# Starting values of the flow-control semaphores, and the completion signal of the edge-scatter phase, in a two-network graph kernel with hand-written synchronisation

A Trainium2 kernel in raw Bass, reviewed for correctness before it was run.

## The reference

~~~python
import numpy as np
import jax
import jax.numpy as jnp
def _softmax(x, axis=-1):
    return jax.nn.softmax(x, axis=axis)
def _gelu(x):
    return jax.nn.gelu(x, approximate=True)
def _silu(x):
    return jax.nn.silu(x)
def _sigmoid(x):
    return jax.nn.sigmoid(x)
def _layernorm(x, axis=-1, eps=1e-05):
    m = jnp.mean(x, axis=axis, keepdims=True)
    v = jnp.var(x, axis=axis, keepdims=True)
    return (x - m) / jnp.sqrt(v + eps)
def _scatter_add(tgt, idx, src, axis=0):
    return tgt.at[idx].add(src)
def _segment_sum(src, seg, n):
    return jax.ops.segment_sum(src, seg, n)
kernel_name = 'mk_gnn_resnorm_d2_gnn_r16_fe7fdb'
def setup_inputs(seed: int=0):
    np.random.seed(seed)
    _w = jnp.asarray
    def _rec_inputs():
        import jax
        import jax.numpy as jnp
        _gk = jax.random.key(seed)
        x = -0.0003713 + 1 * jax.random.normal(jax.random.fold_in(_gk, 1), (6250, 128), jnp.float32)
        src = jax.random.randint(jax.random.fold_in(_gk, 2), (200000,), 0, 6250, jnp.int32)
        dst = jax.random.randint(jax.random.fold_in(_gk, 3), (200000,), 0, 6250, jnp.int32)
        _o = jnp.argsort(dst, stable=True)
        src = src[_o]
        dst = dst[_o]
        edge_weight = jax.random.uniform(jax.random.fold_in(_gk, 12), (200000,), jnp.float32, 0.0, 0.999999)
        return (x, src, dst, edge_weight)
    x, src, dst, edge_weight = _rec_inputs()
    def _L0_gnn_setup():
        import jax, jax.numpy as jnp
        import numpy as np
        N = 6250
        E = 100000
        H = 128
        L = 3
        def _gru_cell(m, h, w_ih, w_hh, b_ih, b_hh):
            gi = m @ w_ih.T + b_ih
            gh = h @ w_hh.T + b_hh
            i_r, i_z, i_n = jnp.split(gi, 3, axis=-1)
            h_r, h_z, h_n = jnp.split(gh, 3, axis=-1)
            r = jax.nn.sigmoid(i_r + h_r)
            zg = jax.nn.sigmoid(i_z + h_z)
            n = jnp.tanh(i_n + r * h_n)
            return (1.0 - zg) * n + zg * h
        key = jax.random.key(seed)
        ks = jax.random.split(key, 8)
        z = jax.random.normal(ks[0], (N, H), dtype=jnp.float32)
        edge_index = jax.random.randint(ks[1], (2, E), 0, N, dtype=jnp.int64)
        edge_weight = jax.random.uniform(ks[2], (E,), dtype=jnp.float32)
        s = 1.0 / np.sqrt(H)
        weight = jax.random.uniform(ks[3], (L, H, H), minval=-s, maxval=s, dtype=jnp.float32)
        w_ih = jax.random.uniform(ks[4], (3 * H, H), minval=-s, maxval=s, dtype=jnp.float32)
        w_hh = jax.random.uniform(ks[5], (3 * H, H), minval=-s, maxval=s, dtype=jnp.float32)
        b_ih = jax.random.uniform(ks[6], (3 * H,), minval=-s, maxval=s, dtype=jnp.float32)
        b_hh = jax.random.uniform(ks[7], (3 * H,), minval=-s, maxval=s, dtype=jnp.float32)
        return {'z': z, 'edge_weight': edge_weight, 'weight': weight, 'w_ih': w_ih, 'w_hh': w_hh, 'b_ih': b_ih, 'b_hh': b_hh, 'edge_index': edge_index}
    _L0_gnn_all = _L0_gnn_setup()
    _L0_gnn_in = {k: v for k, v in _L0_gnn_all.items() if k in ('weight', 'w_ih', 'w_hh', 'b_ih', 'b_hh')}
    del _L0_gnn_all
    def _L1_gnn_setup():
        import jax, jax.numpy as jnp
        import numpy as np
        N_NODES = 6250
        N_EDGES = 100000
        D = 128
        NUM_LAYERS = 3
        def _gin_layer(x, src, dst, W, b):
            agg = jax.ops.segment_sum(x[src], dst, num_segments=N_NODES)
            h = (x + agg) @ W.T + b
            return jax.nn.relu(h)
        key = jax.random.key(seed)
        ks = jax.random.split(key, 2 + 2 * NUM_LAYERS)
        x = jax.random.normal(ks[0], (N_NODES, D), dtype=jnp.float32)
        edge_index = jax.random.randint(ks[1], (2, N_EDGES), 0, N_NODES, dtype=jnp.int64)
        scale = 1.0 / np.sqrt(D)
        inp = {'x': x, 'edge_index': edge_index}
        for i in range(NUM_LAYERS):
            inp[f'W{i}'] = jax.random.uniform(ks[2 + 2 * i], (D, D), dtype=jnp.float32, minval=-scale, maxval=scale)
            inp[f'b{i}'] = jax.random.uniform(ks[3 + 2 * i], (D,), dtype=jnp.float32, minval=-scale, maxval=scale)
        return inp
    _L1_gnn_all = _L1_gnn_setup()
    _L1_gnn_in = {k: v for k, v in _L1_gnn_all.items() if k in ('W0', 'b0', 'W1', 'b1', 'W2', 'b2')}
    del _L1_gnn_all
    return {'x': x, 'src': src, 'dst': dst, 'edge_weight': edge_weight, 'L0_gnn_weight': _L0_gnn_in['weight'], 'L0_gnn_w_ih': _L0_gnn_in['w_ih'], 'L0_gnn_w_hh': _L0_gnn_in['w_hh'], 'L0_gnn_b_ih': _L0_gnn_in['b_ih'], 'L0_gnn_b_hh': _L0_gnn_in['b_hh'], 'L1_gnn_W0': _L1_gnn_in['W0'], 'L1_gnn_b0': _L1_gnn_in['b0'], 'L1_gnn_W1': _L1_gnn_in['W1'], 'L1_gnn_b1': _L1_gnn_in['b1'], 'L1_gnn_W2': _L1_gnn_in['W2'], 'L1_gnn_b2': _L1_gnn_in['b2']}
def reference(x, src, dst, edge_weight, L0_gnn_weight, L0_gnn_w_ih, L0_gnn_w_hh, L0_gnn_b_ih, L0_gnn_b_hh, L1_gnn_W0, L1_gnn_b0, L1_gnn_W1, L1_gnn_b1, L1_gnn_W2, L1_gnn_b2):
    import jax
    import jax.numpy as jnp
    def _L0_gnn_ref(z, edge_weight, weight, w_ih, w_hh, b_ih, b_hh, edge_index):
        import jax, jax.numpy as jnp
        import numpy as np
        N = 6250
        E = 100000
        H = 128
        L = 3
        def _gru_cell(m, h, w_ih, w_hh, b_ih, b_hh):
            gi = m @ w_ih.T + b_ih
            gh = h @ w_hh.T + b_hh
            i_r, i_z, i_n = jnp.split(gi, 3, axis=-1)
            h_r, h_z, h_n = jnp.split(gh, 3, axis=-1)
            r = jax.nn.sigmoid(i_r + h_r)
            zg = jax.nn.sigmoid(i_z + h_z)
            n = jnp.tanh(i_n + r * h_n)
            return (1.0 - zg) * n + zg * h
        src = edge_index[0]
        dst = edge_index[1]
        x = z
        for l in range(L):
            m = x @ weight[l]
            msg = m[src] * edge_weight[:, None]
            agg = jax.ops.segment_sum(msg, dst, num_segments=N)
            x = _gru_cell(agg, x, w_ih, w_hh, b_ih, b_hh)
        return x
    def _L1_gnn_ref(x, edge_index, W0, b0, W1, b1, W2, b2):
        import jax, jax.numpy as jnp
        import numpy as np
        N_NODES = 6250
        N_EDGES = 100000
        D = 128
        NUM_LAYERS = 3
        def _gin_layer(x, src, dst, W, b):
            agg = jax.ops.segment_sum(x[src], dst, num_segments=N_NODES)
            h = (x + agg) @ W.T + b
            return jax.nn.relu(h)
        src, dst = (edge_index[0], edge_index[1])
        for W, b in ((W0, b0), (W1, b1), (W2, b2)):
            x = _gin_layer(x, src, dst, W, b)
        return x
    edge_index = jnp.stack([src, dst])
    x = _layernorm(x + _L0_gnn_ref(x, edge_weight, L0_gnn_weight, L0_gnn_w_ih, L0_gnn_w_hh, L0_gnn_b_ih, L0_gnn_b_hh, edge_index), axis=-1)
    x = _layernorm(x + _L1_gnn_ref(x, edge_index, L1_gnn_W0, L1_gnn_b0, L1_gnn_W1, L1_gnn_b1, L1_gnn_W2, L1_gnn_b2), axis=-1)
    return x
_drawn_inputs = setup_inputs
def setup_inputs(seed=0):
    import zlib
    import numpy as np
    out = dict(_drawn_inputs(seed))
    spreads = {}
    factors = {'L1_gnn_b0': 3.709, 'L1_gnn_b1': 34.591, 'L1_gnn_b2': 200.0}
    for name, (base, spread) in spreads.items():
        noise = np.random.default_rng([zlib.crc32(name.encode()), seed]).standard_normal(out[name].shape)
        drawn = base * np.exp(spread * noise) if base else spread * noise
        out[name] = jnp.asarray(drawn.astype(out[name].dtype))
    for name, factor in factors.items():
        out[name] = (out[name] * factor).astype(out[name].dtype)
    return out
~~~

## The kernel before

This version passed the check below.

~~~python
from contextlib import ExitStack
import concourse.bass as bass
from concourse import mybir
F32 = mybir.dt.float32
I32 = mybir.dt.int32
ALU = mybir.AluOpType
ACT = mybir.ActivationFunctionType
P = 128
N_NODES = 6250
N_EDGES = 200000
N_LAYERS = 3
EPS = 1e-5
TILES = -(-N_NODES // P)
NODES = TILES * P
FULL = N_NODES // P
TAIL = N_NODES - FULL * P
GROUPS = 14
GW = NODES // GROUPS
SUB = GW // 2
STRIPS = NODES // SUB
SLABS = 7
SH = TILES // SLABS
ROW = TILES * SUB
SIZE = STRIPS * P * ROW
EB = 125
BLOCKS = N_EDGES // EB
CHUNK = 4
CHUNKS = [(c, min(CHUNK, TILES - c)) for c in range(0, TILES, CHUNK)]
NC = len(CHUNKS)
def gnn_program(nc, x, src, dst, edge_weight, gnn_w, w_ih, w_hh, b_ih, b_hh,
                W0, b0, W1, b1, W2, b2, out):
    ctx = ExitStack()
    with ctx:
        def sb(name, shape, dt=F32):
            return ctx.enter_context(nc.sbuf_tensor(name, shape, dt))
        def sem(name):
            return ctx.enter_context(nc.semaphore(name))
        adj_w = nc.dram_tensor("adj_w", [SIZE + P], F32).ap()
        adj_c = nc.dram_tensor("adj_c", [SIZE + P], F32).ap()
        def strips(adj):
            return adj[0:SIZE].rearrange("(u p h c) -> p u h c", p=P, h=TILES, c=SUB)
        xT = sb("xT", [P, NODES])
        resT = sb("resT", [P, NODES])
        Y = sb("Y", [P, TILES, P])
        ring = sb("ring", [P, SLABS, 2, SH, SUB])
        ident = sb("ident", [P, P])
        aggS = sb("aggS", [P, 2, GW])
        r_t = sb("r_t", [P, GW])
        z_t = sb("z_t", [P, GW])
        t_t = sb("t_t", [P, GW])
        n_t = sb("n_t", [P, GW])
        w_raw = sb("w_raw", [P, 9, P])
        wT = sb("wT", [P, 9, P])
        gw = sb("gw", [P, N_LAYERS, P])
        wcur = sb("wcur", [P, P])
        bih = sb("bih", [P, 3])
        bhh = sb("bhh", [P, 3])
        brz = sb("brz", [P, 2])
        bg = sb("bg", [P, 3])
        bcur = sb("bcur", [P, 1])
        eps_t = sb("eps_t", [P, 1])
        stats = sb("stats", [P, CHUNK, 6])
        mv = sb("mv", [P, 2, CHUNK, 2])
        std = sb("std", [P, 2, CHUNK])
        rstd = sb("rstd", [P, 2, CHUNK])
        src_c = sb("src_c", [EB, 1], I32)
        dst_c = sb("dst_c", [EB, 1], I32)
        src_r = sb("src_r", [EB, EB], I32)
        dst_r = sb("dst_r", [EB, EB], I32)
        w_r = sb("w_r", [EB, EB])
        same = sb("same", [EB, EB])
        both = sb("both", [EB, EB])
        junk = sb("junk", [EB, EB])
        earlier = sb("earlier", [EB, EB])
        thresholds = sb("thresholds", [EB, STRIPS - 1])
        tjunk = sb("tjunk", [EB, STRIPS - 1])
        row_id = sb("row_id", [EB, 1])
        w_sum = sb("w_sum", [EB, 1])
        count = sb("count", [EB, 1])
        n_before = sb("n_before", [EB, 1])
        lo_i = sb("lo_i", [EB, 1], I32)
        hi_i = sb("hi_i", [EB, 1], I32)
        scal = sb("scal", [EB, 8])
        part_i = sb("part_i", [EB, 2], I32)
        cell = sb("cell", [EB, 1], I32)
        ps = ctx.enter_context(nc.psum_tensor("ps", [P, 8, 512], F32))
        s_const = sem("s_const")
        s_in = sem("s_in")
        s_zfill = sem("s_zfill")
        s_zero = sem("s_zero")
        s_ld = [sem(f"s_ld{i}") for i in range(5)]
        s_bv = sem("s_bv")
        s_scw = sem("s_scw")
        s_scc = sem("s_scc")
        s_slab = [sem(f"s_slab{s}") for s in range(SLABS)]
        s_used = sem("s_used")
        s_setp = sem("s_setp")
        s_setv = sem("s_setv")
        s_yp = sem("s_yp")
        s_ye = sem("s_ye")
        s_agg = sem("s_agg")
        s_evac = sem("s_evac")
        s_gate = sem("s_gate")
        s_rz = sem("s_rz")
        s_gv = sem("s_gv")
        s_n = sem("s_n")
        s_cur = sem("s_cur")
        s_lnv = sem("s_lnv")
        s_lnp = sem("s_lnp")
        s_lna = sem("s_lna")
        s_lnb = sem("s_lnb")
        s_lnc = sem("s_lnc")
        s_lnd = sem("s_lnd")
        s_out = sem("s_out")
        s_mark_dve = sem("s_mark_dve")
        s_mark_pool = sem("s_mark_pool")
        s_mark_pe = sem("s_mark_pe")
        GV = 5
        BV = 19
        N_IN = 17
        N_CONST = 7
        FREE = 1
        LN_STEPS = sum(1 + 3 * n + 1 for _, n in CHUNKS)
        SET0 = 1
        SET_ALL = SET0 + NC + 3 + 1
        LN_TAIL = []
        total = 0
        for _, n in CHUNKS:
            total += 3 * n + 1
            LN_TAIL.append(total)
        ring_flat = ring[:, :, :, :, :].rearrange("p s u h c -> p (s u h c)")
        def tile_cols(t, n=1):
            return slice(t * P, (t + n) * P)
        block = ctx.enter_context(nc.Block())
        @block.sync
        def _(sp):
            sp.wait_ge(s_setv, 1)
            sp.dma_start(Y[:, 0:FULL, :], x[0:FULL * P, :].rearrange("(t p) f -> p t f", p=P)).then_inc(s_in, 16)
            sp.dma_start(Y[0:TAIL, FULL, :], x[FULL * P:N_NODES, :]).then_inc(s_in, 16)
            sp.dma_start(w_raw[:, 0:3, :], w_ih.rearrange("(c p) f -> p c f", p=P)).then_inc(s_in, 16)
            sp.dma_start(w_raw[:, 3:6, :], w_hh.rearrange("(c p) f -> p c f", p=P)).then_inc(s_in, 16)
            for k, w in enumerate((W0, W1, W2)):
                sp.dma_start(w_raw[:, 6 + k, :], w).then_inc(s_in, 16)
            sp.dma_start(gw[:, :, :], gnn_w.rearrange("l i o -> i l o")).then_inc(s_in, 16)
            sp.wait_ge(s_zfill, 1)
            for adj in (adj_w, adj_c):
                for u in range(STRIPS):
                    sp.dma_start(adj[u * P * ROW:(u + 1) * P * ROW].rearrange("(p e) -> p e", p=P),
                                 ring_flat[:, 0:ROW]).then_inc(s_zero, 16)
            with sp.Fori(0, BLOCKS) as b:
                edges = bass.ds(b * EB, EB)
                sp.wait_ge(s_bv, BV * b)
                cols = [(src_c, src), (dst_c, dst)]
                for k, (t, a) in enumerate(cols):
                    sp.dma_start(t[:, :], a[edges].rearrange("(p o) -> p o", o=1)).then_inc(s_ld[k], 16)
                for k, (t, a) in enumerate(((src_r, src), (dst_r, dst), (w_r, edge_weight))):
                    sp.dma_start(t[:, :], a[edges].rearrange("(o e) -> o e", o=1).to_broadcast([EB, EB]))\
                      .then_inc(s_ld[2 + k], 16)
            sp.wait_ge(s_scw, 16 * BLOCKS)
            sp.wait_ge(s_scc, 16 * BLOCKS)
            def slabs(adj, g, n):
                for s in range(SLABS):
                    sp.wait_ge(s_used, SLABS * n + s + 1)
                    sp.dma_start(ring[:, s, :, :, :],
                                 strips(adj)[:, bass.ds(2 * g, 2), s * SH:(s + 1) * SH, :]).then_inc(s_slab[s], 16)
            for net, adj in enumerate((adj_w, adj_c)):
                with sp.Fori(0, N_LAYERS) as l:
                    with sp.Fori(0, GROUPS) as g:
                        slabs(adj, g, (net * N_LAYERS + l) * GROUPS + g)
            sp.wait_ge(s_lnv, LN_STEPS * 2)
            sp.dma_start(out[0:FULL * P, :].rearrange("(t p) f -> p t f", p=P), Y[:, 0:FULL, :]).then_inc(s_out, 16)
            sp.dma_start(out[FULL * P:N_NODES, :], Y[0:TAIL, FULL, :]).then_inc(s_out, 16)
            sp.wait_ge(s_out, 32)
        @block.gpsimd
        def _(pool):
            pool.memset(ident[:, :], 0.0).then_inc(s_const, 1)
            pool.memset(earlier[:, :], 1.0).then_inc(s_const, 1)
            pool.wait_ge(s_const, 2)
            pool.affine_select(out=ident[:, :], in_=ident[:, :], compare_op=ALU.not_equal, fill=1.0,
                               base=0, pattern=[[-1, P]], channel_multiplier=1).then_inc(s_const, 1)
            pool.affine_select(out=earlier[:, :], in_=earlier[:, :], compare_op=ALU.is_gt, fill=0.0,
                               base=0, pattern=[[-1, EB]], channel_multiplier=1).then_inc(s_const, 1)
            pool.iota(thresholds[:, :], pattern=[[SUB, STRIPS - 1]], base=SUB, channel_multiplier=0,
                      allow_small_or_imprecise_dtypes=True).then_inc(s_const, 1)
            pool.iota(row_id[:, :], pattern=[[0, 1]], base=0, channel_multiplier=1,
                      allow_small_or_imprecise_dtypes=True).then_inc(s_const, 1)
            pool.memset(eps_t[:, :], EPS).then_inc(s_const, 1)
            pool.wait_ge(s_zero, 16 * 2 * STRIPS)
            with pool.Fori(0, BLOCKS) as b:
                pool.wait_ge(s_bv, BV * (b + 1))
                pool.sem_inc(s_mark_pool, 1)
                for adj, val, s in ((adj_w, w_sum, s_scw), (adj_c, count, s_scc)):
                    pool.indirect_dma_start(out=adj.rearrange("(e o) -> e o", o=1),
                                            out_offset=bass.IndirectOffsetOnAxis(ap=cell[:, 0:1], axis=0),
                                            in_=val[:, :], in_offset=None, compute_op=ALU.add).then_inc(s, 16)
                pool.wait_ge(s_scw, 16 * (b + 1))
                pool.wait_ge(s_scc, 16 * (b + 1))
        @block.tensor
        def _(pe):
            pe.sem_inc(s_used, SLABS)
            pe.sem_inc(s_evac, FREE)
            pe.sem_inc(s_gate, FREE)
            pe.wait_ge(s_const, N_CONST)
            pe.wait_ge(s_in, 16 * N_IN)
            for j, (c, n) in enumerate(CHUNKS):
                if j >= 2:
                    pe.wait_ge(s_setv, SET0 + j - 1)
                for k in range(n):
                    mm = pe.transpose(ps[:, 6 + j % 2, k * P:(k + 1) * P], Y[:, c + k, :], ident[:, :])
                mm.then_inc(s_setp, 1)
            for j in range(9):
                mm = pe.transpose(ps[:, j // 4, (j % 4) * P:(j % 4 + 1) * P], w_raw[:, j, :], ident[:, :])
            mm.then_inc(s_setp, 1)
            pe.wait_ge(s_setv, SET_ALL)
            def node_major(layer, w):
                for j, (c, n) in enumerate(CHUNKS):
                    pe.wait_ge(s_ye, NC * layer + max(j - 1, 0))
                    for k in range(n):
                        mm = pe.matmul(ps[:, 6 + j % 2, k * P:(k + 1) * P], xT[:, tile_cols(c + k)], w,
                                       start=True, stop=True)
                    mm.then_inc(s_yp, 1)
                pe.wait_ge(s_ye, NC * layer + NC)
                pe.sem_inc(s_mark_pe, 1)
            def aggregate(n, bank, last=True):
                pe.wait_ge(s_evac, n)
                for s in range(SLABS):
                    pe.wait_ge(s_slab[s], 16 * (n + 1))
                    for k in range(SH):
                        h = s * SH + k
                        mm = pe.matmul(ps[:, bank, 0:GW], Y[:, h, :], ring[:, s, :, k, :],
                                       start=(h == 0), stop=(last and h == TILES - 1))
                    mm.then_inc(s_used, 1)
            def gates(n, par, g):
                xg = xT[:, bass.ds(g * GW, GW)]
                pe.wait_ge(s_evac, FREE + n + 1)
                pe.wait_ge(s_rz, 2 * n)
                pe.wait_ge(s_gv, GV * n)
                for bank, c in ((2, 0), (3, 1)):
                    pe.matmul(ps[:, bank, 0:GW], wT[:, c, :], aggS[:, par, :], start=True, stop=False)
                    pe.matmul(ps[:, bank, 0:GW], wT[:, 3 + c, :], xg, start=False, stop=True)
                pe.matmul(ps[:, 4, 0:GW], wT[:, 2, :], aggS[:, par, :], start=True, stop=True)
                pe.matmul(ps[:, 5, 0:GW], wT[:, 5, :], xg, start=True, stop=True).then_inc(s_gate, 1)
            with pe.Fori(0, N_LAYERS) as l:
                n0 = l * GROUPS
                pe.wait_ge(s_gv, GV * n0)
                node_major(l, gw[:, bass.ds(l, 1), :].rearrange("p o f -> p (o f)"))
                aggregate(n0, 0)
                with pe.Fori(0, GROUPS // 2 - 1) as i:
                    n = n0 + 2 * i
                    aggregate(n + 1, 1)
                    gates(n, 0, 2 * i)
                    aggregate(n + 2, 0)
                    gates(n + 1, 1, 2 * i + 1)
                aggregate(n0 + GROUPS - 1, 1)
                gates(n0 + GROUPS - 2, 0, GROUPS - 2)
                gates(n0 + GROUPS - 1, 1, GROUPS - 1)
            def ln_forward(which):
                for j, (c, n) in enumerate(CHUNKS):
                    pe.wait_ge(s_lnv, which * LN_STEPS + NC + (LN_TAIL[j - 2] if j >= 2 else 0))
                    for k in range(n):
                        mm = pe.transpose(ps[:, 6 + j % 2, k * P:(k + 1) * P], xT[:, tile_cols(c + k)], ident[:, :])
                    mm.then_inc(s_lnp, 1)
            ln_forward(0)
            for j, (c, n) in enumerate(CHUNKS):
                pe.wait_ge(s_lnv, NC + LN_TAIL[j])
                if j >= 2:
                    pe.wait_ge(s_lnc, j - 1)
                    pe.wait_ge(s_lnd, j - 1)
                for k in range(n):
                    mm = pe.transpose(ps[:, 4 + j % 2, k * P:(k + 1) * P], Y[:, c + k, :], ident[:, :])
                mm.then_inc(s_lnb, 1)
            pe.wait_ge(s_lnc, NC)
            with pe.Fori(0, N_LAYERS) as l:
                n0 = (N_LAYERS + l) * GROUPS
                pe.wait_ge(s_evac, FREE + n0)
                pe.wait_ge(s_cur, 2 * (l + 1))
                node_major(N_LAYERS + l, wcur[:, :])
                with pe.Fori(0, GROUPS // 2) as i:
                    for par in range(2):
                        n = n0 + 2 * i + par
                        aggregate(n, par, last=False)
                        pe.matmul(ps[:, par, 0:GW], wcur[:, :], xT[:, bass.ds((2 * i + par) * GW, GW)],
                                  start=False, stop=True).then_inc(s_agg, 1)
            pe.wait_ge(s_evac, FREE + 2 * N_LAYERS * GROUPS)
            ln_forward(1)
        @block.scalar
        def _(act):
            for t, b in ((bih, b_ih), (bhh, b_hh)):
                for c in range(3):
                    act.dma_start(t[:, c:c + 1], b[c * P:(c + 1) * P].rearrange("(p o) -> p o", o=1))\
                       .then_inc(s_in, 16)
            for k, b in enumerate((b0, b1, b2)):
                act.dma_start(bg[:, k:k + 1], b.rearrange("(p o) -> p o", o=1)).then_inc(s_in, 16)
            def evac(n, par):
                act.wait_ge(s_used, SLABS * (n + 2))
                act.wait_ge(s_gate, n)
                act.activation(aggS[:, par, :], ps[:, par, 0:GW], ACT.Copy).then_inc(s_evac, 1)
            def update(n):
                act.wait_ge(s_gate, FREE + n + 1)
                act.wait_ge(s_gv, GV * n)
                act.activation(r_t[:, :], ps[:, 2, 0:GW], ACT.Sigmoid, bias=brz[:, 0:1]).then_inc(s_rz, 1)
                act.activation(z_t[:, :], ps[:, 3, 0:GW], ACT.Sigmoid, bias=brz[:, 1:2]).then_inc(s_rz, 1)
                act.wait_ge(s_gv, GV * n + 2)
                act.activation(n_t[:, :], t_t[:, :], ACT.Tanh).then_inc(s_n, 1)
            act.wait_ge(s_setv, SET_ALL)
            with act.Fori(0, N_LAYERS) as l:
                n0 = l * GROUPS
                evac(n0, 0)
                with act.Fori(0, GROUPS // 2 - 1) as i:
                    n = n0 + 2 * i
                    evac(n + 1, 1)
                    update(n)
                    evac(n + 2, 0)
                    update(n + 1)
                evac(n0 + GROUPS - 1, 1)
                update(n0 + GROUPS - 2)
                update(n0 + GROUPS - 1)
            def ln_std(which):
                done = 0
                for j, (c, n) in enumerate(CHUNKS):
                    act.wait_ge(s_lnv, which * LN_STEPS + NC + (LN_TAIL[j - 1] if j else 0) + 2 * n)
                    act.activation(std[:, j % 2, 0:n], mv[:, j % 2, 0:n, 1:2].rearrange("p t o -> p (t o)"), ACT.Sqrt,
                                   bias=eps_t[:, 0:1]).then_inc(s_lna, 1)
            ln_std(0)
            for j, (c, n) in enumerate(CHUNKS):
                act.wait_ge(s_lnc, j + 1)
                act.activation(resT[:, tile_cols(c, n)], ps[:, 4 + j % 2, 0:n * P], ACT.Copy).then_inc(s_lnd, 1)
            with act.Fori(0, N_LAYERS) as l:
                act.wait_ge(s_cur, 2 * (l + 1))
                with act.Fori(0, GROUPS // 2) as i:
                    for par in range(2):
                        g = 2 * i + par
                        act.wait_ge(s_agg, l * GROUPS + g + 1)
                        act.activation(xT[:, bass.ds(g * GW, GW)], ps[:, par, 0:GW], ACT.Relu, bias=bcur[:, 0:1])\
                           .then_inc(s_evac, 1)
            ln_std(1)
        @block.vector
        def _(dve):
            dve.memset(Y[:, FULL, :], 0.0).then_inc(s_setv, 1)
            dve.memset(ring_flat[:, 0:ROW], 0.0).then_inc(s_zfill, 1)
            for j, (c, n) in enumerate(CHUNKS):
                dve.wait_ge(s_setp, j + 1)
                dve.tensor_copy(xT[:, tile_cols(c, n)], ps[:, 6 + j % 2, 0:n * P]).then_inc(s_setv, 1)
            dve.wait_ge(s_setp, NC + 1)
            for j in range(3):
                n = min(4, 9 - 4 * j)
                dve.tensor_copy(wT[:, 4 * j:4 * j + n, :], ps[:, j, 0:n * P].rearrange("p (c f) -> p c f", f=P))\
                   .then_inc(s_setv, 1)
            dve.tensor_tensor(brz[:, :], bih[:, 0:2], bhh[:, 0:2], ALU.add).then_inc(s_setv, 1)
            dve.wait_ge(s_setv, SET_ALL)
            dve.tensor_copy(resT[:, :], xT[:, :]).then_inc(s_setv, 1)
            dve.wait_ge(s_setv, SET_ALL + 1)
            dve.wait_ge(s_const, N_CONST)
            with dve.Fori(0, BLOCKS) as b:
                for s in s_ld:
                    dve.wait_ge(s, 16 * (b + 1))
                dve.wait_ge(s_scw, 16 * b)
                dve.wait_ge(s_scc, 16 * b)
                done = [0]
                def step(ins):
                    done[0] += 1
                    ins.then_inc(s_bv, 1)
                    if done[0] < BV:
                        dve.wait_ge(s_bv, BV * b + done[0])
                strip, major, minor, col, rep, keep, m1, m2 = (scal[:, i:i + 1] for i in range(8))
                step(dve.tensor_scalar(same[:, :], src_r[:, :], src_c[:, 0:1], None, ALU.is_equal))
                step(dve.scalar_tensor_tensor(out=both[:, :], in0=dst_r[:, :], scalar=dst_c[:, 0:1], in1=same[:, :],
                                              op0=ALU.is_equal, op1=ALU.mult))
                for other, acc in ((w_r, w_sum), (both, count), (earlier, n_before)):
                    step(dve.tensor_tensor_reduce(junk[:, :], both[:, :], other[:, :], 1.0, 0.0, ALU.mult, ALU.add,
                                                  acc[:, :]))
                step(dve.tensor_scalar(lo_i[:, :], src_c[:, :], P - 1, None, ALU.bitwise_and))
                step(dve.tensor_scalar(hi_i[:, :], src_c[:, :], 7, None, ALU.logical_shift_right))
                step(dve.tensor_scalar(m1, dst_c[:, :], 1.0, None, ALU.mult))
                step(dve.tensor_scalar(tjunk[:, :], thresholds[:, :], m1, 0.0, ALU.is_le, ALU.add,
                                       accum_out=strip))
                step(dve.scalar_tensor_tensor(out=major, in0=strip, scalar=float(P), in1=lo_i[:, :],
                                              op0=ALU.mult, op1=ALU.add))
                step(dve.scalar_tensor_tensor(out=col, in0=strip, scalar=float(-SUB), in1=dst_c[:, :],
                                              op0=ALU.mult, op1=ALU.add))
                step(dve.scalar_tensor_tensor(out=minor, in0=hi_i[:, :], scalar=float(SUB), in1=col,
                                              op0=ALU.mult, op1=ALU.add))
                step(dve.tensor_scalar(rep, n_before[:, :], 0.0, None, ALU.is_gt))
                step(dve.tensor_scalar(keep, n_before[:, :], 0.0, None, ALU.is_equal))
                step(dve.tensor_scalar(m1, major, float(ROW), keep, ALU.mult, ALU.mult))
                step(dve.scalar_tensor_tensor(out=part_i[:, 0:1], in0=rep, scalar=float(SIZE), in1=m1,
                                              op0=ALU.mult, op1=ALU.add))
                step(dve.tensor_scalar(m2, minor, keep, None, ALU.mult))
                step(dve.scalar_tensor_tensor(out=part_i[:, 1:2], in0=rep, scalar=row_id[:, 0:1], in1=m2,
                                              op0=ALU.mult, op1=ALU.add))
                dve.sem_inc(s_mark_dve, 1)
                step(dve.tensor_tensor(cell[:, :], part_i[:, 0:1], part_i[:, 1:2], ALU.add))
                assert done[0] == BV
            def take_node_major(layer):
                for j, (c, n) in enumerate(CHUNKS):
                    dve.wait_ge(s_yp, NC * layer + j + 1)
                    dve.tensor_copy(Y[:, c:c + n, :], ps[:, 6 + j % 2, 0:n * P].rearrange("p (c f) -> p c f", f=P))\
                       .then_inc(s_ye, 1)
            with dve.Fori(0, N_LAYERS) as l:
                take_node_major(l)
                with dve.Fori(0, GROUPS) as g:
                    n = l * GROUPS + g
                    xg = xT[:, bass.ds(g * GW, GW)]
                    dve.wait_ge(s_gate, FREE + n + 1)
                    dve.wait_ge(s_n, n)
                    dve.wait_ge(s_rz, 2 * n + 1)
                    dve.scalar_tensor_tensor(out=t_t[:, :], in0=ps[:, 5, 0:GW], scalar=bhh[:, 2:3], in1=r_t[:, :],
                                             op0=ALU.add, op1=ALU.mult).then_inc(s_gv, 1)
                    dve.wait_ge(s_gv, GV * n + 1)
                    dve.scalar_tensor_tensor(out=t_t[:, :], in0=ps[:, 4, 0:GW], scalar=bih[:, 2:3], in1=t_t[:, :],
                                             op0=ALU.add, op1=ALU.add).then_inc(s_gv, 1)
                    dve.wait_ge(s_n, n + 1)
                    dve.tensor_tensor(xg, xg, n_t[:, :], ALU.subtract).then_inc(s_gv, 1)
                    dve.wait_ge(s_gv, GV * n + 3)
                    dve.wait_ge(s_rz, 2 * n + 2)
                    dve.tensor_tensor(xg, xg, z_t[:, :], ALU.mult).then_inc(s_gv, 1)
                    dve.wait_ge(s_gv, GV * n + 4)
                    dve.tensor_tensor(xg, xg, n_t[:, :], ALU.add).then_inc(s_gv, 1)
            def layer_norm(which):
                v0 = which * LN_STEPS
                for j, (c, n) in enumerate(CHUNKS):
                    dve.tensor_tensor(xT[:, tile_cols(c, n)], xT[:, tile_cols(c, n)], resT[:, tile_cols(c, n)],
                                      ALU.add).then_inc(s_lnv, 1)
                v = v0 + NC
                for j, (c, n) in enumerate(CHUNKS):
                    dve.wait_ge(s_lnp, which * NC + j + 1)
                    node = ps[:, 6 + j % 2, 0:n * P].rearrange("p (t f) -> p t f", f=P)
                    for k in range(n):
                        dve.bn_stats(stats[:, k, :], node[:, k, :]).then_inc(s_lnv, 1)
                    dve.wait_ge(s_lnv, v + n)
                    for k in range(n):
                        dve.bn_aggr(mv[:, j % 2, k, :], stats[:, k, :]).then_inc(s_lnv, 1)
                    dve.wait_ge(s_lna, which * NC + j + 1)
                    dve.reciprocal(rstd[:, j % 2, 0:n], std[:, j % 2, 0:n]).then_inc(s_lnv, 1)
                    dve.wait_ge(s_lnv, v + 2 * n + 1)
                    for k in range(n):
                        dve.tensor_scalar(Y[:, c + k, :], node[:, k, :], mv[:, j % 2, k, 0:1],
                                          rstd[:, j % 2, k:k + 1], ALU.subtract, ALU.mult).then_inc(s_lnv, 1)
                    v += 3 * n + 1
            dve.wait_ge(s_gv, GV * N_LAYERS * GROUPS)
            layer_norm(0)
            for j, (c, n) in enumerate(CHUNKS):
                dve.wait_ge(s_lnb, j + 1)
                dve.tensor_copy(xT[:, tile_cols(c, n)], ps[:, 4 + j % 2, 0:n * P]).then_inc(s_lnc, 1)
            with dve.Fori(0, N_LAYERS) as l:
                dve.wait_ge(s_evac, FREE + (N_LAYERS + l) * GROUPS)
                dve.tensor_copy(wcur[:, :], wT[:, bass.ds(6 + l, 1), :].rearrange("p o f -> p (o f)")).then_inc(s_cur, 1)
                dve.tensor_copy(bcur[:, :], bg[:, bass.ds(l, 1)]).then_inc(s_cur, 1)
                take_node_major(N_LAYERS + l)
            dve.wait_ge(s_evac, FREE + 2 * N_LAYERS * GROUPS)
            dve.wait_ge(s_lnd, NC)
            layer_norm(1)
_INS = ['x', 'src', 'dst', 'edge_weight', 'L0_gnn_weight', 'L0_gnn_w_ih', 'L0_gnn_w_hh', 'L0_gnn_b_ih', 'L0_gnn_b_hh',
        'L1_gnn_W0', 'L1_gnn_b0', 'L1_gnn_W1', 'L1_gnn_b1', 'L1_gnn_W2', 'L1_gnn_b2']
def kernel(**inputs):
    import numpy as _np
    import concourse.bacc as _bacc
    from concourse import mybir as _mybir
    from concourse.bass_utils import run_bass_kernel_spmd as _run
    nc = _bacc.Bacc("TRN2", target_bir_lowering=False, num_devices=1)
    arrays, args = {}, []
    for name in _INS:
        a = _np.ascontiguousarray(inputs[name])
        arrays[f"in_{name}"] = a
        args.append(nc.dram_tensor(f"in_{name}", a.shape, _mybir.dt.from_np(a.dtype), kind="ExternalInput").ap())
    args.append(nc.dram_tensor("out_0", (N_NODES, P), _mybir.dt.float32, kind="ExternalOutput").ap())
    gnn_program(nc, *args)
    r = _run(nc, [arrays], core_ids=[0])
    return r.results[0]["out_0"]
~~~

## The change

The change makes every flow-control wait ask for a positive count, so that no first trip waits for a value of zero. The tensor queue raises `s_gv`, `s_rz`, `s_n`, `s_ye`, `s_bv` and `s_scattered` to `START` when it begins, and every wait on them is raised by the same amount; `FREE` becomes 2 and the two waits written as bare `n` become `n + 1`. A new semaphore, `s_scattered`, is raised by the Pool queue once both accumulating DMAs of a block have landed. The loader and the Vector engine wait on it in place of `s_scw` and `s_scc`.

~~~diff
--- before.py
+++ after.py
@@ -91,8 +91,9 @@
         s_ld = [sem(f"s_ld{i}") for i in range(5)]
         s_bv = sem("s_bv")
         s_scw = sem("s_scw")
         s_scc = sem("s_scc")
+        s_scattered = sem("s_scattered")
         s_slab = [sem(f"s_slab{s}") for s in range(SLABS)]
         s_used = sem("s_used")
         s_setp = sem("s_setp")
         s_setv = sem("s_setv")
@@ -118,9 +119,10 @@
         GV = 5
         BV = 19
         N_IN = 17
         N_CONST = 7
-        FREE = 1
+        START = 1
+        FREE = 2
         LN_STEPS = sum(1 + 3 * n + 1 for _, n in CHUNKS)
         SET0 = 1
         SET_ALL = SET0 + NC + 3 + 1
         LN_TAIL = []
@@ -148,17 +150,16 @@
                     sp.dma_start(adj[u * P * ROW:(u + 1) * P * ROW].rearrange("(p e) -> p e", p=P),
                                  ring_flat[:, 0:ROW]).then_inc(s_zero, 16)
             with sp.Fori(0, BLOCKS) as b:
                 edges = bass.ds(b * EB, EB)
-                sp.wait_ge(s_bv, BV * b)
+                sp.wait_ge(s_bv, START + BV * b)
                 cols = [(src_c, src), (dst_c, dst)]
                 for k, (t, a) in enumerate(cols):
                     sp.dma_start(t[:, :], a[edges].rearrange("(p o) -> p o", o=1)).then_inc(s_ld[k], 16)
                 for k, (t, a) in enumerate(((src_r, src), (dst_r, dst), (w_r, edge_weight))):
                     sp.dma_start(t[:, :], a[edges].rearrange("(o e) -> o e", o=1).to_broadcast([EB, EB]))\
                       .then_inc(s_ld[2 + k], 16)
-            sp.wait_ge(s_scw, 16 * BLOCKS)
-            sp.wait_ge(s_scc, 16 * BLOCKS)
+            sp.wait_ge(s_scattered, START + BLOCKS)
             def slabs(adj, g, n):
                 for s in range(SLABS):
                     sp.wait_ge(s_used, SLABS * n + s + 1)
                     sp.dma_start(ring[:, s, :, :, :],
@@ -186,21 +187,24 @@
                       allow_small_or_imprecise_dtypes=True).then_inc(s_const, 1)
             pool.memset(eps_t[:, :], EPS).then_inc(s_const, 1)
             pool.wait_ge(s_zero, 16 * 2 * STRIPS)
             with pool.Fori(0, BLOCKS) as b:
-                pool.wait_ge(s_bv, BV * (b + 1))
+                pool.wait_ge(s_bv, START + BV * (b + 1))
                 pool.sem_inc(s_mark_pool, 1)
                 for adj, val, s in ((adj_w, w_sum, s_scw), (adj_c, count, s_scc)):
                     pool.indirect_dma_start(out=adj.rearrange("(e o) -> e o", o=1),
                                             out_offset=bass.IndirectOffsetOnAxis(ap=cell[:, 0:1], axis=0),
                                             in_=val[:, :], in_offset=None, compute_op=ALU.add).then_inc(s, 16)
                 pool.wait_ge(s_scw, 16 * (b + 1))
                 pool.wait_ge(s_scc, 16 * (b + 1))
+                pool.sem_inc(s_scattered, 1)
         @block.tensor
         def _(pe):
             pe.sem_inc(s_used, SLABS)
             pe.sem_inc(s_evac, FREE)
             pe.sem_inc(s_gate, FREE)
+            for s in (s_gv, s_rz, s_n, s_ye, s_bv, s_scattered):
+                pe.sem_inc(s, START)
             pe.wait_ge(s_const, N_CONST)
             pe.wait_ge(s_in, 16 * N_IN)
             for j, (c, n) in enumerate(CHUNKS):
                 if j >= 2:
@@ -213,17 +217,17 @@
             mm.then_inc(s_setp, 1)
             pe.wait_ge(s_setv, SET_ALL)
             def node_major(layer, w):
                 for j, (c, n) in enumerate(CHUNKS):
-                    pe.wait_ge(s_ye, NC * layer + max(j - 1, 0))
+                    pe.wait_ge(s_ye, START + NC * layer + max(j - 1, 0))
                     for k in range(n):
                         mm = pe.matmul(ps[:, 6 + j % 2, k * P:(k + 1) * P], xT[:, tile_cols(c + k)], w,
                                        start=True, stop=True)
                     mm.then_inc(s_yp, 1)
-                pe.wait_ge(s_ye, NC * layer + NC)
+                pe.wait_ge(s_ye, START + NC * layer + NC)
                 pe.sem_inc(s_mark_pe, 1)
             def aggregate(n, bank, last=True):
-                pe.wait_ge(s_evac, n)
+                pe.wait_ge(s_evac, n + 1)
                 for s in range(SLABS):
                     pe.wait_ge(s_slab[s], 16 * (n + 1))
                     for k in range(SH):
                         h = s * SH + k
@@ -232,18 +236,18 @@
                     mm.then_inc(s_used, 1)
             def gates(n, par, g):
                 xg = xT[:, bass.ds(g * GW, GW)]
                 pe.wait_ge(s_evac, FREE + n + 1)
-                pe.wait_ge(s_rz, 2 * n)
-                pe.wait_ge(s_gv, GV * n)
+                pe.wait_ge(s_rz, START + 2 * n)
+                pe.wait_ge(s_gv, START + GV * n)
                 for bank, c in ((2, 0), (3, 1)):
                     pe.matmul(ps[:, bank, 0:GW], wT[:, c, :], aggS[:, par, :], start=True, stop=False)
                     pe.matmul(ps[:, bank, 0:GW], wT[:, 3 + c, :], xg, start=False, stop=True)
                 pe.matmul(ps[:, 4, 0:GW], wT[:, 2, :], aggS[:, par, :], start=True, stop=True)
                 pe.matmul(ps[:, 5, 0:GW], wT[:, 5, :], xg, start=True, stop=True).then_inc(s_gate, 1)
             with pe.Fori(0, N_LAYERS) as l:
                 n0 = l * GROUPS
-                pe.wait_ge(s_gv, GV * n0)
+                pe.wait_ge(s_gv, START + GV * n0)
                 node_major(l, gw[:, bass.ds(l, 1), :].rearrange("p o f -> p (o f)"))
                 aggregate(n0, 0)
                 with pe.Fori(0, GROUPS // 2 - 1) as i:
                     n = n0 + 2 * i
@@ -292,16 +296,16 @@
             for k, b in enumerate((b0, b1, b2)):
                 act.dma_start(bg[:, k:k + 1], b.rearrange("(p o) -> p o", o=1)).then_inc(s_in, 16)
             def evac(n, par):
                 act.wait_ge(s_used, SLABS * (n + 2))
-                act.wait_ge(s_gate, n)
+                act.wait_ge(s_gate, n + 1)
                 act.activation(aggS[:, par, :], ps[:, par, 0:GW], ACT.Copy).then_inc(s_evac, 1)
             def update(n):
                 act.wait_ge(s_gate, FREE + n + 1)
-                act.wait_ge(s_gv, GV * n)
+                act.wait_ge(s_gv, START + GV * n)
                 act.activation(r_t[:, :], ps[:, 2, 0:GW], ACT.Sigmoid, bias=brz[:, 0:1]).then_inc(s_rz, 1)
                 act.activation(z_t[:, :], ps[:, 3, 0:GW], ACT.Sigmoid, bias=brz[:, 1:2]).then_inc(s_rz, 1)
-                act.wait_ge(s_gv, GV * n + 2)
+                act.wait_ge(s_gv, START + GV * n + 2)
                 act.activation(n_t[:, :], t_t[:, :], ACT.Tanh).then_inc(s_n, 1)
             act.wait_ge(s_setv, SET_ALL)
             with act.Fori(0, N_LAYERS) as l:
                 n0 = l * GROUPS
@@ -353,16 +357,15 @@
             dve.wait_ge(s_const, N_CONST)
             with dve.Fori(0, BLOCKS) as b:
                 for s in s_ld:
                     dve.wait_ge(s, 16 * (b + 1))
-                dve.wait_ge(s_scw, 16 * b)
-                dve.wait_ge(s_scc, 16 * b)
+                dve.wait_ge(s_scattered, START + b)
                 done = [0]
                 def step(ins):
                     done[0] += 1
                     ins.then_inc(s_bv, 1)
                     if done[0] < BV:
-                        dve.wait_ge(s_bv, BV * b + done[0])
+                        dve.wait_ge(s_bv, START + BV * b + done[0])
                 strip, major, minor, col, rep, keep, m1, m2 = (scal[:, i:i + 1] for i in range(8))
                 step(dve.tensor_scalar(same[:, :], src_r[:, :], src_c[:, 0:1], None, ALU.is_equal))
                 step(dve.scalar_tensor_tensor(out=both[:, :], in0=dst_r[:, :], scalar=dst_c[:, 0:1], in1=same[:, :],
                                               op0=ALU.is_equal, op1=ALU.mult))
@@ -401,21 +404,21 @@
                 with dve.Fori(0, GROUPS) as g:
                     n = l * GROUPS + g
                     xg = xT[:, bass.ds(g * GW, GW)]
                     dve.wait_ge(s_gate, FREE + n + 1)
-                    dve.wait_ge(s_n, n)
-                    dve.wait_ge(s_rz, 2 * n + 1)
+                    dve.wait_ge(s_n, START + n)
+                    dve.wait_ge(s_rz, START + 2 * n + 1)
                     dve.scalar_tensor_tensor(out=t_t[:, :], in0=ps[:, 5, 0:GW], scalar=bhh[:, 2:3], in1=r_t[:, :],
                                              op0=ALU.add, op1=ALU.mult).then_inc(s_gv, 1)
-                    dve.wait_ge(s_gv, GV * n + 1)
+                    dve.wait_ge(s_gv, START + GV * n + 1)
                     dve.scalar_tensor_tensor(out=t_t[:, :], in0=ps[:, 4, 0:GW], scalar=bih[:, 2:3], in1=t_t[:, :],
                                              op0=ALU.add, op1=ALU.add).then_inc(s_gv, 1)
-                    dve.wait_ge(s_n, n + 1)
+                    dve.wait_ge(s_n, START + n + 1)
                     dve.tensor_tensor(xg, xg, n_t[:, :], ALU.subtract).then_inc(s_gv, 1)
-                    dve.wait_ge(s_gv, GV * n + 3)
-                    dve.wait_ge(s_rz, 2 * n + 2)
+                    dve.wait_ge(s_gv, START + GV * n + 3)
+                    dve.wait_ge(s_rz, START + 2 * n + 2)
                     dve.tensor_tensor(xg, xg, z_t[:, :], ALU.mult).then_inc(s_gv, 1)
-                    dve.wait_ge(s_gv, GV * n + 4)
+                    dve.wait_ge(s_gv, START + GV * n + 4)
                     dve.tensor_tensor(xg, xg, n_t[:, :], ALU.add).then_inc(s_gv, 1)
             def layer_norm(which):
                 v0 = which * LN_STEPS
                 for j, (c, n) in enumerate(CHUNKS):
@@ -436,9 +439,9 @@
                     for k in range(n):
                         dve.tensor_scalar(Y[:, c + k, :], node[:, k, :], mv[:, j % 2, k, 0:1],
                                           rstd[:, j % 2, k:k + 1], ALU.subtract, ALU.mult).then_inc(s_lnv, 1)
                     v += 3 * n + 1
-            dve.wait_ge(s_gv, GV * N_LAYERS * GROUPS)
+            dve.wait_ge(s_gv, START + GV * N_LAYERS * GROUPS)
             layer_norm(0)
             for j, (c, n) in enumerate(CHUNKS):
                 dve.wait_ge(s_lnb, j + 1)
                 dve.tensor_copy(xT[:, tile_cols(c, n)], ps[:, 4 + j % 2, 0:n * P]).then_inc(s_lnc, 1)
~~~

## The check

The check is the build for the chip, then a run in the instruction-level simulator with its race detector on. The run must end, and the outputs must be finite and agree with the reference within bounds. The ways it can end:

A. it passes
B. a data race: two accesses to the same memory (SBUF, PSUM or DRAM) that nothing orders, a PSUM bank conflict among them
C. a semaphore race: a wait that different increments can meet, or an increment or clear that is not ordered with a wait and can change what the wait sees
D. deadlock or hang: instructions wait on each other for ever, whether the build finds the cycle, the simulator stops, or the run times out
E. NaN or inf turns up in an output or on the way
F. wrong values: finite, but they differ from the reference by more than the check allows
G. a read of memory that was never written or still holds another tile's data, or an access out of bounds
H. the build refuses the kernel: no space, an operand or instruction that the hardware rules do not allow, or a check of the builder such as low-precision accumulation
I. the chip stops the program with an error

## The review, before the run

The arithmetic of the kernel is untouched, so the risk lies in counts, in ordering, and in two queues now raising one semaphore.

**`FREE` = 2.** `aggregate(n)` reuses bank `n % 2`, so it needs n−1 evacuations. The old wait of n with 1 free gave n−1; the new `pe.wait_ge(s_evac, n + 1)` with 2 free also gives n−1. For n=0 and n=1 it asks for 1 and 2, both met by the tensor queue's own `sem_inc`. `evac(n)` overwrites `aggS[:, par, :]`, last read by `gates(n-2)`, and so needs n−1 gates. `act.wait_ge(s_gate, n + 1)` gives n+1−2 = n−1. All other waits on these two semaphores are written through `FREE` and move with it, including `FREE + n0` and `FREE + 2 * N_LAYERS * GROUPS`. The second network's `aggregate` uses the same shifted wait.

**Shifted waits, semaphore by semaphore.**
- `s_gv`: two waits on PE, two on ACT, three inside the DVE loop and one before `layer_norm(0)`. All carry `START`, and five increments per group remain.
- `s_rz`: one wait in `gates` and two on DVE, all shifted.
- `s_n`: two waits on DVE, both shifted.
- `s_ye`: two waits in `node_major`, used by both networks, both shifted.
- `s_bv`: the SP, Pool and `step` waits are all shifted. Its peak is 1 + 19·1600 = 30401, against 30400 before.

No wait on these five keeps its old base.

**Two producers on one semaphore.** The initial increment must precede the regular producer's first one.
- DVE raises `s_bv` only after `dve.wait_ge(s_scattered, START + b)`. At b=0 only PE can meet that, and PE raises `s_bv` before `s_scattered`.
- Pool's first `s_scattered` increment needs `s_bv` at 20, which needs DVE past that wait.
- ACT's increments of `s_rz` and `s_n`, and DVE's of `s_gv`, follow `s_gate` at `FREE + 1`.
- DVE's increments of `s_ye` follow `s_yp`.

Each therefore follows PE's opening instructions. `s_evac` already had PE and ACT as producers in the passing version.

**Scatter hand-off.** This deserves the least trust, because ordering now passes through a queue-side `pool.sem_inc(s_scattered, 1)` rather than directly from DMA completion. Pool first executes `wait_ge(s_scw, 16 * (b + 1))` and the same for `s_scc`, so the chain is DMA landed, Pool wait, increment, DVE or SP wait. The increment stands for those waits and not for an unfinished engine instruction, so the trailing-nop hazard in the PSUM page of the Trainium skill does not apply.

DVE rewrites `w_sum`, `count`, `n_before` and `cell` in trip b only at `START + b`, when blocks 0 to b−1 are scattered. SP reads the adjacency only at `START + BLOCKS` = 1601, which needs all 1600 Pool increments plus the initial one. Pool still waits for both DMAs before the next accumulate into the same DRAM. `ring` is safe as well: Pool waited on `s_zero` before its loop, so the zero-fill reads precede the slab loads.

**Loads of the next block.** SP issues block b at 1 + 19b, when all DVE steps of block b−1 have finished reading `src_c`, `dst_r` and the rest. DVE cannot raise `s_bv` for block b before those loads arrive, so no increment runs ahead of that wait.

**Deadlock.** The new `sem_inc` calls precede every PE wait. SP's first trip needs `s_bv` ≥ 1 and DVE's needs `s_scattered` ≥ 1, both available unconditionally. Pool then waits for DVE, and DVE's next trip waits for Pool, which is the old cycle with the same slack.

**Build.** Expressions of the form int + loop value already exist (`FREE + n + 1`, `N_LAYERS + l`). One semaphore is added to roughly forty. The new loop variable `s` in the tensor body does not disturb `aggregate`, which has its own.

**Unchanged.** PSUM bank use, shapes, dtypes, initialisation and numerics are as in the passing version. An increment of 2 that overshoots a wait of 1 has a precedent in `s_used`, which is raised by 7 at once.

Chances: A 89%, B 3%, C 3%, D 2%, E 0.3%, F 0.7%, G 0.5%, H 1%, I 0.5%.

Forecast: A.

## The result

The version passed the check.

## Which parts matter

Each of these was run through the same check:

- the change without its part at lines 222 to 245 (from `pe.wait_ge(s_ye, NC * layer + NC)`) of the kernel before: failed with a data race ("RaceCondition: Single-core race (core 0) / READ(Y) without proper synchronization with prior op WRITE(Y) which is DVE instruction #35233, but this READ is only synchronized with DVE instructions through #35232. / Prior Instruction I-1776 : DVE TensorCopy wait:S[s_yp]>=R[DVE_tmp_1773] out=[dt.float32@Y_set+6144:[[6272, 128], [1, 128]]] in=[dt.float32@ps_set+3072:[[4096, 128], [1, 128]]]  update:S[s_ye]++1")
- the change without its part at lines 296 to 358 (from `act.wait_ge(s_gate, n)`) of the kernel before: failed with a data race ("RaceCondition: Single-core race (core 0) / READ(t_t) without proper synchronization with prior op WRITE(t_t) which is DVE instruction #35235, but this READ is only synchronized with DVE instructions through #35234. / Prior Instruction I-1812 : DVE TensorScalarPtr wait:S[s_gv]>=R[DVE_tmp_1809] out=[dt.float32@t_t_set:[[448, 128], [1, 448]]] in=[dt.float32@ps_set+2048:[[4096, 128], [1, 448]], dt.float32@bih_set+2:[[3, 128], [1, 1]], dt.float32@t_t_set:[[448, 128], [1, 448]]] op0=AluOpType.add reverse0=False op1=AluOpType.add reverse1=False apply_transpose=")
- the change without its part at lines 364 to 440 (from `dve.wait_ge(s_bv, BV * b + done[0])`) of the kernel before: failed with a data race ("RaceCondition: Single-core race (core 0) / READ(same) without proper synchronization with prior op WRITE(same) which is DVE instruction #21, but this READ is only synchronized with DVE instructions through #20. / Prior Instruction I-1658 : DVE TensorScalarPtr wait:S[s_scattered]>=R[DVE_tmp_1648] out=[dt.float32@same_set:[[125, 125], [1, 125]]] in=[dt.int32@src_r_set:[[125, 125], [1, 125]], dt.int32@src_c_set:[[1, 125], [1, 1]]] op0=AluOpType.is_equal reverse0=False op1=AluOpType.bypass reverse1=False apply_transpose=False is_tensor_scalar_addr=False is_s")

## Why

The change raises starting values and waits together, so each wait must move by exactly the amount its semaphore's start moved. A start raised without its wait lets that wait pass one producer instruction too early. Three runs with parts left out show this on three semaphores.

**`s_ye`, the hand-over of Y.** A layer has NC = 13 copies into Y, and PE goes on to `aggregate` after `pe.wait_ge(s_ye, START + NC * layer + NC)`. With the old base and the start still raised, in layer 0 the count 13 is reached after 12 copies. The run without that part failed on Y. The unordered write starts at Y+6144 = 48·128 and reads ps+3072, which is bank 6. It is therefore the thirteenth chunk (c=48, j=12), the single copy no longer waited for.

**`s_gv`, the input of the tanh.** `act.wait_ge(s_gv, START + GV * n + 2)` must cover both writes of `t_t`. Without START it passes after 5n+1 Vector increments, so only the first write is covered. The failing run names the second write, which reads ps+2048 (bank 4) and `bih_set+2`.

**`s_bv`, the chain inside a block.** `step` waits at `START + BV * b + done[0]`. Unshifted, the wait after step 1 of block 0 asks for 1, which PE's `sem_inc` alone supplies. The run failed on `same` with Vector instruction #21. Before the loop that engine has 2 memsets, 13 + 3 copies, one add and one copy, 20 in all, so #21 is step 1 of block 0.

**PE's starting increments.** They come before every regular producer's first increment. The Vector engine enters the edge loop only after `dve.wait_ge(s_setv, SET_ALL)`. Reaching that count needs `s_setp` increments, which PE issues after its starting increments. Leaving out PE's increment of `s_bv` would leave SP at `sp.wait_ge(s_bv, START + BV * b)` in trip 0 with a count of 0, while the Vector engine waits for SP's loads (not run).

**`FREE` = 2.** `pe.wait_ge(s_evac, n + 1)` still stands for n−1 evacuations. In the first network it is covered in any case, because `gates(n)` waits for `FREE + n + 1` and comes before `aggregate(n + 2)` on PE. In the second network there are no gates, and this wait alone protects the bank after a layer's first two groups. The old `n` would let `aggregate(n0 + 2)` start with only n0 evacuations, while bank 0 may still be being read for group n0 (not run; the run that reverted this line stopped earlier, on Y). `act.wait_ge(s_gate, n + 1)` is covered by the preceding `update` in ACT's order.

**`s_scattered`.** Pool raises it after its waits on `s_scw` and `s_scc` for the block, so `START + b` means b blocks have landed. `sp.wait_ge(s_scattered, START + BLOCKS)` asks for 1601, which needs all 1600 blocks.

**Not settled.** Each reverted part holds several waits, and each run reports one race. The shifts of `s_rz` and `s_n`, the waits in `gates` and the wait before `layer_norm(0)` are backed by counting only. The run without the middle part also put the Vector engine back on `s_scw` and `s_scc`, and its report concerned `t_t`, so no run shows that its wait on `s_scattered` is needed. The version before also passed, so the change itself is not shown to be necessary.

## On a chip

The simulator pass leaves open whether the chip sees the accumulated DRAM data as landed when Pool executes `pool.sem_inc(s_scattered, 1)`; the preceding waits for 16·(b+1) on `s_scw` and `s_scc` make it so by the DMA page of the Trainium skill, which says only the full increment means that all data has landed. Nothing shown gives the largest value a semaphore may hold, and `s_bv` reaches 30401.

Apart from the change, both versions form `cell` on the Vector engine as an int32 add of the two columns of `part_i`, with values up to SIZE + 124 = 39338108. The VectorE page of the Trainium skill says that integer operands are converted to fp32 there and are exact only below 2^24, yet both versions passed the check with this int32 add, so that line is not shown to hold for it.

## The review in hindsight

The forecast of A was right. The deciding step was the tally under "Shifted waits, semaphore by semaphore", ending in "No wait on these five keeps its old base". All three failing runs report a race that an unshifted wait on one of those semaphores (`s_ye`, `s_gv`, `s_bv`) explains.

Two points could be sharper. The review gave the least trust to the scatter hand-off, while the demonstrated fragility is in the plain shifted waits. It also treated the raised `s_evac` wait alike in both networks; reading `gates` shows that it is redundant in the first and, after a layer's first two groups, carries the ordering alone in the second. For the order of PE's starting increments, `dve.wait_ge(s_setv, SET_ALL)` gives a shorter argument than the chain through `s_scattered`.

## What to carry to other kernels

When a semaphore's starting value changes, list every wait on it in every queue and check that each moved by the same amount; here, where the start rose by one and each producer instruction adds one, a wait left behind passed one producer instruction early, as the runs showed for `s_ye`, `s_gv` and `s_bv`. Check waits of an engine on its own semaphore as well, since the `same` race was between two steps of one Vector chain. For each wait, name the last increment that must meet it and the instruction that makes that increment.
